# A change to a kernel

A Trainium2 kernel in raw Bass. Each change is traced through the code before it is run; then its result is given, and at the end why.

## The inputs

The reference program's inputs, by name, type and shape:

~~~text
x: float32 [8, 512, 512]
ctx_1024: float32 [8, 77, 512]
mask_Bx1xSxS2_ik1: int32 [8, 1, 512, 77]
L0_xattn_Wv: float32 [32, 32]
L0_xattn_Wk: float32 [32, 32]
L0_xattn_Wq: float32 [32, 32]
L0_xattn_Wo: float32 [512, 512]
L0_xattn_bo: float32 [512]
L0_ffn_w1: float32 [2048, 512]
L0_ffn_conv_w: float32 [2048, 1, 3]
L0_ffn_conv_b: float32 [2048]
L0_ffn_w2: float32 [512, 2048]
L1_xattn_Wq: float32 [1024, 512]
L1_xattn_bq: float32 [1024]
L1_xattn_Wk: float32 [1024, 512]
L1_xattn_bk: float32 [1024]
L1_xattn_Wv: float32 [1024, 512]
L1_xattn_bv: float32 [1024]
L1_xattn_Wo: float32 [512, 1024]
L1_ffn_moe_router: float32 [512, 8]
L1_ffn_moe_w13: float32 [8, 512, 2048]
L1_ffn_moe_w2: float32 [8, 1024, 512]
~~~

## The kernel

This version passes the check below. Parts that the changes do not touch are left out, as marked.

~~~python
from contextlib import ExitStack
import numpy as np
import concourse.bass as bass
from concourse import mybir
F32 = mybir.dt.float32
BF16 = mybir.dt.bfloat16
F16 = mybir.dt.float16
I32 = mybir.dt.int32
U32 = mybir.dt.uint32
ALU = mybir.AluOpType
ACT = mybir.ActivationFunctionType
AX = mybir.AxisListType
P = 128
B, S, D = 8, 512, 512
KEYS = 77
H = 16
TPS = S // P
NT = B * TPS
KD = D // P
BK = B * KEYS
# ... lines 21 to 27 left out
    def __init__(self, engine, sem, base=0):
        self.engine, self.sem, self.base, self.n = engine, sem, base, 0
# ... lines 30 to 33 left out
def at_least(engine, sem, value):
    if not (isinstance(value, int) and value <= 0):
        engine.wait_ge(sem, value)
# ... lines 37 to 82 left out
def context(nc, core, x_in, w, bv_row, keys0, values0, keys1_out, values1_out):
# ... lines 84 to 90 left out
    with ExitStack() as stack:
        sb = lambda name, shape, dt=F32: stack.enter_context(nc.sbuf_tensor("c_" + name, shape, dt))
        sem = stack.enter_context(Signals(nc, "c_"))
# ... lines 94 to 106 left out
        small_in = sem("small_in"); wv_in = sem("wv_in"); ctx_in = sem("ctx_in"); bv_in = sem("bv_in"); layer1_in = sem("layer1_in")
# ... lines 108 to 113 left out
        for n in (0, 1):
            for c in range(CH[n]):
                products += [("keys", n, c, 0, 512), ("keys", n, c, 512, BK)]
            for r in range(BLOCKS if n else B):
# ... lines 118 to 128 left out
        def _(sp):
            for j in range(4):
                sp.dma_start(wk4[:, j, :], w["wk0"]).then_inc(small_in, 16)
            sp.dma_start(wq[:, :], w["wq0"]).then_inc(small_in, 16)
# ... lines 133 to 142 left out
            for u, (kind, n, i, lo, hi) in enumerate(products):
# ... lines 144 to 148 left out
                elif n == 1 and kind == "values" and hi == CH[n] * P:
# ... lines 150 to 168 left out
        def _(pe):
            pe.wait_ge(small_in, 16 * 5)
# ... lines 171 to 175 left out
            for u, (kind, n, i, lo, hi) in enumerate(products):
# ... lines 177 to 181 left out
                for k in range(KD):
# ... lines 183 to 186 left out
                    elif kind == "keys":
                        last = nc.tensor.matmul(out[:, 0:hi - lo], wk[:, k, i * P:(i + 1) * P], ctx_t[:, k, lo:hi],
                                                start=(k == 0), stop=(k == KD - 1))
                    elif n == 0:
# ... lines 191 to 198 left out
        def _(act):
            act.wait_ge(ctx_in, 32)
            for u, (kind, n, i, lo, hi) in enumerate(products):
# ... lines 202 to 205 left out
                if kind == "keys":
                    target = keys[1][:, 0, i, lo:hi] if n == 1 else keys[0][:, i, lo:hi]
                    nc.scalar.activation(target, src[:, 0:hi - lo], ACT.Identity,
                                         bias=bk[:, i:i + 1] if n == 1 else 0.0).then_inc(product_copied, 1)
                else:
                    nc.scalar.activation(values[0][:, i, lo:hi], src[0:KEYS, :], ACT.Copy
# ... lines 212 to 243 left out
def attention0(nc, core, keys, values, w):
# ... lines 245 to 249 left out
    with ExitStack() as stack:
        sb = lambda name, shape, dt=F32: stack.enter_context(nc.sbuf_tensor("a0_" + name, shape, dt))
        pb = lambda name, shape, dt=F32: stack.enter_context(nc.psum_tensor("a0_" + name, shape, dt))
        sem = lambda name: stack.enter_context(nc.semaphore("a0_" + name))
# ... lines 254 to 263 left out
        bias = sb("bias", [P, NT, KEYS], BF16)
        scores = [pb(f"scores{h}", [P, 2, 512]) for h in range(2)]
        ring = [pb(f"ring{i}", [P, 512]) for i in range(3)]
        out = pb("out", [P, 512])
# ... lines 268 to 276 left out
        for step in range(-1, NT + 2):
# ... lines 278 to 281 left out
            if 0 <= step - 1 < NT:
                for q in range(ROWS_OF):
                    unit["flip", step - 1, q] = len(unit)
# ... lines 285 to 309 left out
        def _(pe):
# ... lines 311 to 332 left out
            def flip(t, q):
                u = unit["flip", t, q]
                pe.wait_ge(probs_ready, 2 * t + q // 2 + 1)
                ring_free(u)
                for c in range(CH):
                    last = nc.tensor.transpose(bank(u)[0:KEYS, c * P:(c + 1) * P],
                                               heads(e[:, t % 2, q // 2, :])[:, q % 2 * CH + c, :], core.ident[:, :])
                last.then_inc(unit_ready, 1)
            def mix(t):
                u = unit["mix", t]
                pe.wait_ge(unit_copied, unit["flip", t, ROWS_OF - 1] + 1)
# ... lines 344 to 359 left out
            for step in range(NT + 3):
# ... lines 361 to 372 left out
                if 1 <= step <= NT:
                    for q in range(ROWS_OF):
                        flip(step - 1, q)
        @block.scalar
        def _(act):
            norm_on_act(nc, act, core, variance_ready, root_ready)
            act.wait_ge(steps, NORM_STEPS)
            def norm(t):
                if t >= 2:
                    act.wait_ge(unit_ready, unit["turn", t - 2] + 1)
                nc.scalar.activation(xn[:, t % 2, :], core.x[:, t, :], ACT.Identity, bias=core.shift[:, t:t + 1],
                                     scale=core.rstd[:, t:t + 1]).then_inc(xn_made, 1)
            def turned(t):
# ... lines 386 to 389 left out
                nc.scalar.activation(xn_t[:, t % 2, :, :], bank(u)[:, :].rearrange("p (k n) -> p k n", k=KD), ACT.Copy
                                     ).then_inc(unit_copied, 1)
            def exponential(t, half):
                act.wait_ge(shifted, 2 * t + half + 1)
                nc.scalar.activation(e[:, t % 2, half, :], e[:, t % 2, half, :], ACT.Exp, scale=SCALE
                                     ).then_inc(exp_done, 1)
            def flipped(t, q):
                u = unit["flip", t, q]
# ... lines 398 to 400 left out
                nc.scalar.activation(probs_t[:, t % 2, q * CH:(q + 1) * CH, :],
                                     bank(u)[0:KEYS, :].rearrange("p (c n) -> p c n", c=CH), ACT.Copy
                                     ).then_inc(unit_copied, 1)
            def mixed(t):
# ... lines 405 to 408 left out
                nc.scalar.activation(mixed_t[:, t % 2, :, :], bank(u)[:, :].rearrange("p (c n) -> p c n", c=CH),
                                     ACT.Copy).then_inc(unit_copied, 1)
# ... lines 411 to 428 left out
        def _(dve):
            norm_on_dve(nc, dve, core, Chain(dve, steps), variance_ready, root_ready)
            def masks(b):
                nc.vector.tensor_scalar(bias[:, b * TPS:(b + 1) * TPS, :], mask[:, b * TPS:(b + 1) * TPS, :], 0, MASKED,
                                        ALU.is_equal, ALU.mult).then_inc(bias_made, 1)
            def shift(t, half):
# ... lines 435 to 437 left out
                if t >= 2:
                    dve.wait_ge(unit_ready, unit["flip", t - 2, 2 * half + 1] + 1)
                if t % TPS == 0 and half == 0:
                    dve.wait_ge(bias_made, t // TPS + 1)
                nc.vector.tensor_tensor(grouped(now), raw, bias[:, t, :].unsqueeze(1).unsqueeze(1).broadcast_to(
# ... lines 443 to 464 left out
            for step in range(NT + 4):
# ... lines 466 to 470 left out
                if step % TPS == 1 and step // TPS + 1 < B:
# ... lines 472 to 476 left out
def attention1(nc, core, plan, w):
# ... lines 478 to 491 left out
    with ExitStack() as stack:
        sb = lambda name, shape, dt=F32: stack.enter_context(nc.sbuf_tensor("a1_" + name, shape, dt))
        pb = lambda name, shape, dt=F32: stack.enter_context(nc.psum_tensor("a1_" + name, shape, dt))
        sem = lambda name: stack.enter_context(nc.semaphore("a1_" + name))
# ... lines 496 to 507 left out
        before = sb("before", [P, P], BF16)
# ... lines 509 to 552 left out
        scores = [pb(f"scores{h}", [P, 2, 512]) for h in range(2)]
        ring = [pb(f"ring{i}", [P, 512]) for i in range(3)]
        out = pb("out", [P, 512])
# ... lines 556 to 577 left out
        def turns(step):
            b, i = divmod(step, TPS)
            return range(TPS * (b + 1) + 2 * i, TPS * (b + 1) + 2 * i + 2) if i < 2 and b + 1 < B else ()
        def projections(step):
            b, i = divmod(step, TPS)
            return range(CH // 2 * (i - 2), CH // 2 * (i - 1)) if i >= 2 and b + 1 < B else ()
# ... lines 584 to 609 left out
        for step in range(STEPS):
# ... lines 611 to 618 left out
            for q in range(QUARTERS if 1 <= step <= NT else 0):
                place(("flip", step - 1, q), by_dve=False)
# ... lines 621 to 639 left out
        def _(sp):
# ... lines 641 to 645 left out
            for b in range(B):
# ... lines 647 to 654 left out
            sp.wait_ge(unit_ready, unit["query", B - 1, CH - 1] + 1)
            sp.wait_ge(scores_ready, 2 * TPS * (B - 1))
# ... lines 657 to 668 left out
        def _(pool):
# ... lines 670 to 683 left out
            def split(t):
# ... lines 685 to 688 left out
                if t == LATE:
                    pool.wait_ge(unit_ready, unit["query", B - 1, CH - 1] + 1)
# ... lines 691 to 731 left out
        def _(pe):
            def ring_free(u):
# ... lines 734 to 736 left out
                elif past >= 0:
# ... lines 738 to 805 left out
            def flip(t, q):
                u = unit["flip", t, q]
                pe.wait_ge(probs_ready, 2 * t + q // 2 + 1)
                ring_free(u)
                for c in range(PER):
                    last = nc.tensor.transpose(bank(u)[0:KEYS, c * P:(c + 1) * P],
                                               heads(e[:, t % 2, q // 2, :])[:, q % 2 * PER + c, :], core.ident[:, :])
                last.then_inc(unit_ready, 1)
            def mix(t, m):
                b = t // TPS
                u = unit["mix", t, m]
                pe.wait_ge(unit_copied, copied[unit["flip", t, 2 * m + 1]])
# ... lines 818 to 843 left out
            for step in range(STEPS):
# ... lines 845 to 860 left out
                if 1 <= step <= NT:
                    for q in range(QUARTERS):
                        flip(step - 1, q)
# ... lines 864 to 872 left out
        def _(act):
# ... lines 874 to 876 left out
            def norm(key):
# ... lines 878 to 886 left out
                nc.scalar.activation(xn[:, n % 2, :], core.x[:, t, :], ACT.Identity, bias=core.shift[:, t:t + 1],
                                     scale=core.rstd[:, t:t + 1]).then_inc(xn_made, 1)
            def route_turned(t):
# ... lines 890 to 893 left out
                nc.scalar.activation(row_t[:, :, t % 2, :], bank(u)[:, :].rearrange("p (k n) -> p k n", k=KD),
                                     ACT.Copy).then_inc(unit_copied, 1)
            def turned(t):
# ... lines 897 to 901 left out
                nc.scalar.activation(xn_t[:, 0, :, i * P:(i + 1) * P],
                                     bank(u)[:, :].rearrange("p (k n) -> p k n", k=KD), ACT.Copy
                                     ).then_inc(unit_copied, 1)
            def projected(b, c):
# ... lines 906 to 911 left out
                nc.scalar.activation(query[b % 2][:, 0, c, :], bank(u)[:, :], ACT.Identity, bias=bq[:, c:c + 1]
                                     ).then_inc(unit_copied, 1)
            def part_copy(t):
# ... lines 915 to 918 left out
                nc.scalar.activation(part_t[:, :, :], bank(u)[:, 0:2 * P].rearrange("p (i n) -> p i n", i=2), ACT.Copy
                                     ).then_inc(unit_copied, 1)
            def split_high(n):
                act.wait_ge(chunk_in[n % 2], 16 * (n // 2 + 1))
                nc.scalar.activation(weight_parts(plan, 0, n)[0], raw_chunk(n), ACT.Copy).then_inc(chunk_high, 1)
            def exponential(t, half):
                act.wait_ge(shifted, 2 * t + half + 1)
                nc.scalar.activation(e[:, t % 2, half, :], e[:, t % 2, half, :], ACT.Exp, scale=SCALE
                                     ).then_inc(exp_done, 1)
            def flipped(t, q):
                u = unit["flip", t, q]
# ... lines 930 to 932 left out
                nc.scalar.activation(probs_t[0:KEYS, t % 2, q * PER:(q + 1) * PER, :],
                                     bank(u)[0:KEYS, :].rearrange("p (c n) -> p c n", c=PER), ACT.Copy
                                     ).then_inc(unit_copied, 1)
            def mixed(t, m):
# ... lines 937 to 940 left out
                nc.scalar.activation(mixed_t[:, t % 2, 0, m * PER:(m + 1) * PER, :],
                                     bank(u)[:, :].rearrange("p (c n) -> p c n", c=PER), ACT.Copy
# ... lines 943 to 949 left out
            for k in range(KD):
                nc.scalar.activation(wq[:, 0, k, :], raw_q[:, k, :], ACT.Copy).then_inc(weights_high, 1)
# ... lines 952 to 954 left out
            for c in range(CH):
                projected(0, c)
                if c % 2:
                    if c == 1:
                        act.wait_ge(wo_in, 16)
                    nc.scalar.activation(wo[:, 0, c - 1:c + 1, :], raw_o[:, c - 1:c + 1, :], ACT.Copy
# ... lines 961 to 1007 left out
        def _(dve):
# ... lines 1009 to 1028 left out
            def shift(t, half):
# ... lines 1030 to 1034 left out
                if t >= 2:
                    dve.wait_ge(unit_ready, unit["flip", t - 2, 2 * half + 1] + 1)
# ... lines 1037 to 1184 left out
                    turned_rest(t)
                if step < NT:
                    for half in range(2):
                        invert(step, half)
                if step in norms_at and step < TAIL:
                    norms(norms_at[step])
                if 3 <= step < NT + 3:
                    add(step - 3)
                    if step + 1 in norms_at:
                        moments(norms_at[step + 1])
                if step in rows_at:
                    rows_of(rows_at[step])
                if step + 1 in norms_at and step + 1 >= TAIL:
                    norms(norms_at[step + 1])
                route(step)
                for c in projections(step):
                    projected_rest(step // TPS + 1, c)
            slots()
def ffn(nc, core, w, hidden, w1_in):
    HID = 4 * D
    HC = HID // P
    BUF = 4
    GROUPS = ((0, 5), (5, 10), (10, 14), (14, HC))
    FULL = 127.0
    SMALLEST = 1e-5
    def low_halves(a):
        return a.rearrange("p c n -> p (c n)").bitcast(F16).rearrange(
            "p (c n two) -> p c n two", c=a.shape[1], two=2)[:, :, :, 0]
    with ExitStack() as stack:
        sb = lambda name, shape, dt=F32: stack.enter_context(nc.sbuf_tensor("f_" + name, shape, dt))
        pb = lambda name, shape, dt=F32: stack.enter_context(nc.psum_tensor("f_" + name, shape, dt))
        sem = stack.enter_context(Signals(nc, "f_"))
        w1 = sb("w1", [P, KD, HID], BF16)
        w2 = sb("w2", [P, HC, D], F16)
        shared = sb("shared", [P, HC * D])
# ... lines 1220 to 1226 stand in the diff
        inv_mean = sb("inv_mean", [P, 2])
        ones = sb("ones", [P, P])
        whole = sb("whole", [P, 1])
        back = sb("back", [P, 1])
        ident_16 = sb("ident_16", [P, P], F16)
        ones_16 = sb("ones_16", [P, P], F16)
        minus = sb("minus", [P, P], F16)
        w2_sums = sb("w2_sums", [P, D], F16)
        conv_w = sb("conv_w", [P, HC, 3])
        conv_b = sb("conv_b", [P, HC])
        xn = sb("xn", [P, TPS, D])
        top = sb("top", [P, TPS])
        up = sb("up", [P, TPS])
        wide = sb("wide", [P, TPS, P])
        xq = low_halves(xn[:, :, :])
        xq_t = sb("xq_t", [P, 2, KD, S], BF16)
        down_row = sb("down_row", [P, 2, S])
        padded = sb("padded", [P, BUF, S + 2])
        tops = sb("tops", [P, 2, S])
        top2 = sb("top2", [P, TPS])
        up2 = sb("up2", [P, TPS])
        down2 = sb("down2", [P, TPS])
        up2_row = sb("up2_row", [P, S])
# ... lines 1250 to 1257 stand in the diff
        xn_made = sem("xn_made"); up_made = sem("up_made"); wide_made = sem("wide_made")
        rounding = sem("rounding")
        columns_ready = sem("columns_ready"); columns_copied = sem("columns_copied")
        front_ready = sem("front_ready"); front_copied = sem("front_copied")
        row_ready = sem("row_ready"); row_copied = sem("row_copied")
        product_ready = sem("product_ready"); scaled_down = sem("scaled_down")
        taps_made = sem("taps_made"); left_added = sem("left_added"); right_added = sem("right_added")
        hidden_made = sem("hidden_made")
        tops_made = sem("tops_made"); tops_flipped = sem("tops_flipped"); wide2_made = sem("wide2_made")
        row2_ready = sem("row2_ready"); row2_copied = sem("row2_copied")
        scaled_up = sem("scaled_up"); rounded = sem("rounded")
        hq_used = sem("hq_used"); out_added = sem("out_added")
        row_zeroed = sem("row_zeroed")
        steps = sem("steps"); norm_steps = sem("norm_steps")
        group_steps = sem("group_steps"); top_steps = sem("top_steps"); stats_made = sem("stats_made")
        block = stack.enter_context(nc.Block("ffn"))
        def iterations(engine, iteration):
            iteration(0, 0, True, False, True)
            iteration(1, 1, True, True, True)
            with engine.Fori(1, B // 2 - 1) as half:
                iteration(2 * half, 0, True, True, True)
                iteration(2 * half + 1, 1, True, True, True)
            iteration(B - 2, 0, True, True, True)
            iteration(B - 1, 1, True, True, False)
            iteration(B, 0, False, True, False)
        @block.sync
        def _(sp):
            sp.dma_start(raw[1].rearrange("p (k n) -> p k n", k=HC), w["w2_t"].rearrange("(k p) n -> p k n", p=P)
                         ).then_inc(w2_in, 16)
            sp.dma_start(conv_w[:, :, :], w["conv_w"]).then_inc(small_in, 16)
            sp.dma_start(conv_b[:, :], w["conv_b"]).then_inc(small_in, 16)
            sp.wait_ge(row_zeroed, 1)
            blocks = ROWS // P // FILLS
            for f in range(FILLS):
                sp.wait_ge(left_added, HC * f + 1)
                part = w["sorted_x"][f * blocks * P:(f + 1) * blocks * P, :]
                sp.dma_start(part.rearrange("(s p) d -> p s d", p=P),
                             zero_row[:, :].unsqueeze(1).broadcast_to([P, blocks, 2 * D])).then_inc(w["cleared"], 16)
            sp.dma_start(w["sorted_y"].rearrange("(s p) d -> p s d", p=P),
                         zero_row[:, :].bitcast(F32).unsqueeze(1).broadcast_to([P, SLOTS, D])).then_inc(w["cleared"], 16)
        @block.gpsimd
        def _(pool):
            pool.wait_ge(steps, NORM_STEPS)
            nc.gpsimd.memset(ones[:, :], 1.0).then_inc(zeroed, 1)
            nc.gpsimd.memset(whole[:, :], WHOLE).then_inc(zeroed, 1)
            nc.gpsimd.memset(back[:, :], -OFFSET).then_inc(zeroed, 1)
            nc.gpsimd.tensor_copy(ident_16[:, :], core.ident[:, :]).then_inc(zeroed, 1)
            nc.gpsimd.memset(ones_16[:, :], 1.0).then_inc(zeroed, 1)
            nc.gpsimd.memset(minus[:, :], -OFFSET / P).then_inc(zeroed, 1)
            nc.gpsimd.memset(padded[:, :, 0:1], 0.0).then_inc(zeroed, 1)
            nc.gpsimd.memset(padded[:, :, S + 1:S + 2], 0.0).then_inc(zeroed, 1)
            nc.gpsimd.memset(zero_row[:, :], 0.0).then_inc(row_zeroed, 1)
            def iteration(b, parity, has_middle, has_back, has_front):
                def scale_up(j):
                    if has_back and j < HC:
                        nc.gpsimd.tensor_tensor(hidden[:, j, :], hidden[:, j, :], up2_row[:, :], ALU.mult
                                                ).then_inc(scaled_up, 1)
                if has_back:
                    pool.wait_ge(row2_copied, b)
                scale_up(0)
                scale_up(1)
                for j in range(HC):
# ... lines 1320 to 1328 stand in the diff
                pe.wait_ge(half_summed, 2 * i + 1)
                if i == 0:
                    pe.wait_ge(first_summed, 1)
                bank = (scales_bank, out[1])[i]
                nc.tensor.matmul(bank[:, 0:1], ones[:, :], sums[:, i, 0:1], start=True, stop=False)
                nc.tensor.matmul(bank[:, 0:1], ones[:, :], sums[:, i, 1:2], start=False, stop=True
# ... lines 1335 to 1340 stand in the diff
                        last = nc.tensor.transpose(front[:, i, k * P:(k + 1) * P],
                                                   xq[:, 2 * pair + i, k * P:(k + 1) * P], ident_16[:, :])
                last.then_inc(front_ready, 1)
            def scales_row(n):
                pe.wait_ge(wide_made, n + 1)
                at_least(pe, row2_copied, n - 1)
                for i in range(TPS):
                    last = nc.tensor.matmul(scales_bank[:, i * P:(i + 1) * P], wide[:, i, :], core.ident[:, :],
                                            start=True, stop=True)
                last.then_inc(row_ready, 1)
            pe.wait_ge(zeroed, 6)
            weight_sums(0)
            pe.wait_ge(weights_made, 1)
            weight_sums(1)
            scales_row(0)
            for pair in range(TPS // 2):
                flip(0, pair)
            pe.wait_ge(front_copied, TPS // 2)
            def first(b, j, parity):
                at_least(pe, scaled_down, HC * b + j - 1)
                for k in range(KD):
                    last = nc.tensor.matmul(product[j % 2][:, :], w1[:, k, j % HC * P:(j % HC + 1) * P],
                                            xq_t[:, parity, k, :], start=(k == 0), stop=(k == KD - 1))
                last.then_inc(product_ready, 1)
            first(0, 0, 0)
            first(0, 1, 0)
            def iteration(b, parity, has_middle, has_back, has_front):
                done = b - 1
                def second(j):
                    if not has_back or j < 0:
                        return
                    if j == 0:
                        pe.wait_ge(columns_copied, 1)
                        at_least(pe, out_added, TPS * done)
                        for i in range(TPS):
                            nc.tensor.matmul(out[i][:, :], minus[:, :], w2_sums[:, :], start=True, stop=False)
                    pe.wait_ge(rounded, HC * done + j + 1)
                    for i in range(TPS):
                        last = nc.tensor.matmul(out[i][:, :], hq[:, j, i * P:(i + 1) * P], w2[:, j, :],
                                                start=False, stop=(j == HC - 1))
                    last.then_inc(hq_used, 1)
                LAG = 1
                for j in range(HC + LAG):
                    if has_middle and j + 2 < HC:
                        first(b, j + 2, parity)
                    elif has_front and HC <= j + 2 < HC + 2:
                        if j + 2 == HC:
                            pe.wait_ge(front_copied, TPS // 2 * (b + 2))
# ... lines 1389 to 1396 stand in the diff
                        column_sums = nc.tensor.matmul(out[0][:, :], ones_16[:, :], w2[:, j, :], start=(j == 0),
                                                       stop=(j == HC - 1))
                        if j == HC - 1:
# ... lines 1400 to 1406 stand in the diff
                    last.then_inc(tops_flipped, 1)
                    pe.wait_ge(wide2_made, b + 1)
                    for i in range(TPS):
                        last = nc.tensor.matmul(scales_bank[:, i * P:(i + 1) * P], wide[:, i, :],
                                                core.ident[:, :], start=True, stop=True)
                    last.then_inc(row2_ready, 1)
            iterations(pe, iteration)
        @block.scalar
        def _(act):
            norm_on_act(nc, act, core, variance_ready, root_ready)
            def normed(n, i):
                t = TPS * n + i
                at_least(act, front_ready, TPS // 2 * n)
                nc.scalar.activation(xn[:, i, :], core.x[:, t, :], ACT.Identity, bias=column(core.shift, t),
                                     scale=column(core.rstd, t)).then_inc(xn_made, 1)
            def to_whole(n, i):
                act.wait_ge(up_made, n + 1)
                nc.scalar.activation(xn[:, i, :], xn[:, i, :], ACT.Identity, bias=whole[:, :], scale=up[:, i:i + 1]
                                     ).then_inc(rounding, 1)
            def copy_row(n, parity):
                act.wait_ge(row_ready, n + 1)
                at_least(act, scaled_down, HC * (n - 1))
                nc.scalar.activation(down_row[:, parity, :], scales_bank[:, :], ACT.Copy, scale=mean[:, 0:1]
                                     ).then_inc(row_copied, 1)
            def copy_front(n, pair, parity):
                at_least(act, product_ready, HC * (n - 1))
                act.wait_ge(front_ready, TPS // 2 * n + pair + 1)
                for i in range(2):
                    t = 2 * pair + i
                    last = nc.scalar.activation(xq_t[:, parity, :, t * P:(t + 1) * P],
                                                front[:, i, :].rearrange("p (k n) -> p k n", k=KD), ACT.Identity,
                                                bias=back[:, :])
                last.then_inc(front_copied, 1)
            def sum_half(i, half, arrived, weights):
                n = HC * D // 2
                act.wait_ge(arrived, 16)
                at_least(act, half_summed, 2 * i + half - 1)
                nc.scalar.activation(weights[:, :, :].rearrange("p c n -> p (c n)").bitcast(F32),
                                     raw[i][:, half * n:(half + 1) * n], ACT.Abs,
                                     accum_out=sums[:, i, half:half + 1]).then_inc(half_summed, 1)
            sum_half(0, 1, w1_in, w1)
            act.wait_ge(zeroed, 3)
            act.wait_ge(steps, NORM_STEPS)
            for i in range(TPS):
                normed(0, i)
            for half in range(2):
                sum_half(1, half, w2_in, w2)
            for i in range(TPS):
                to_whole(0, i)
            copy_row(0, 0)
            for pair in range(TPS // 2):
                copy_front(0, pair, 0)
# ... lines 1459 to 1469 stand in the diff
                def silu(j):
                    act.wait_ge(right_added, HC * b + j + 1)
                    if has_back:
                        act.wait_ge(hq_used, HC * done + j + 1)
                    nc.scalar.activation(hidden[:, j, :], y[:, j % BUF, :], ACT.Silu).then_inc(hidden_made, 1)
                def round_up(j):
                    if has_back:
                        act.wait_ge(scaled_up, HC * done + j + 1)
                        nc.scalar.activation(hidden[:, j, :], hidden[:, j, :], ACT.Identity, bias=whole[:, :]
                                             ).then_inc(rounded, 1)
                if not has_middle:
                    for j in range(HC):
                        round_up(j)
                if has_middle:
                    for j in range(HC):
                        if j + 1 < HC or has_front:
                            taps(b, j + 1)
                        round_up(j)
                        if j > 0:
                            silu(j - 1)
                        if has_front:
                            if j in (0, 1):
                                normed(b + 1, 2 * j)
                                normed(b + 1, 2 * j + 1)
                            elif j in (4, 5):
                                to_whole(b + 1, 2 * j - 8)
# ... lines 1496 to 1503 stand in the diff
                    nc.scalar.activation(w2_sums[:, :], out[0][:, :], ACT.Copy).then_inc(columns_copied, 1)
                if has_middle:
                    act.wait_ge(row2_ready, b + 1)
                    at_least(act, scaled_up, HC * b)
                    nc.scalar.activation(up2_row[:, :], scales_bank[:, :], ACT.Copy).then_inc(row2_copied, 1)
            iterations(act, iteration)
        @block.vector
        def _(dve):
            norm_on_dve(nc, dve, core, Chain(dve, steps), variance_ready, root_ready)
            chain = Chain(dve, steps, NORM_STEPS)
            def ternary(i, arrived, weights):
                flat = weights[:, :, :].rearrange("p c n -> p (c n)")
                dve.wait_ge(arrived, 16)
                if i == 0:
                    nc.vector.tensor_reduce(sums[:, 0, 0:1], raw[0][:, 0:HC * D // 2], AX.X, ALU.add,
                                            apply_absolute_value=True).then_inc(first_summed, 1)
                dve.wait_ge(sums_ready, i + 1)
                bank = (scales_bank, out[1])[i]
                chain(nc.vector.tensor_scalar(mean[:, i:i + 1], bank[:, 0:1], 1.0 / (D * HID), SMALLEST,
                                              ALU.mult, ALU.max))
                chain(nc.vector.reciprocal(inv_mean[:, i:i + 1], mean[:, i:i + 1]))
                chain(nc.vector.tensor_scalar(raw[i], raw[i], inv_mean[:, i:i + 1], MAGIC, ALU.mult, ALU.add))
                chain(nc.vector.tensor_scalar(raw[i], raw[i], MAGIC, 1.0, ALU.subtract, ALU.min))
                nc.vector.tensor_scalar(flat, raw[i], -1.0, None, ALU.max).then_inc(weights_made, 1)
            def scales(n):
                norm = Chain(dve, norm_steps, 3 * n)
                dve.wait_ge(xn_made, TPS * (n + 1))
                at_least(dve, wide_made, n)
                at_least(dve, rounding, TPS * n)
                norm(nc.vector.tensor_reduce(top[:, :], xn[:, :, :], AX.X, ALU.max, apply_absolute_value=True))
                norm(nc.vector.tensor_scalar(top[:, :], top[:, :], SMALLEST, None, ALU.max))
                norm(nc.vector.reciprocal(up[:, :], top[:, :]))
                nc.vector.tensor_scalar(up[:, :], up[:, :], FULL, None, ALU.mult).then_inc(up_made, 1)
                at_least(dve, row2_ready, n - 1)
                nc.vector.tensor_scalar(wide[:, :, :], top[:, :].unsqueeze(2).broadcast_to([P, TPS, P]),
                                        1.0 / FULL, None, ALU.mult).then_inc(wide_made, 1)
            ternary(0, w1_in, w1)
            scales(0)
            ternary(1, w2_in, w2)
# ... lines 1543 to 1550 stand in the diff
            scale_down(0, 0, 0)
            scale_down(0, 1, 0)
            def iteration(b, parity, has_middle, has_back, has_front):
                done = b - 1
                def largest(g):
                    lo, hi = GROUPS[g]
                    chain = Chain(dve, group_steps, (2 * len(GROUPS) - 2) * b + max(2 * g - 1, 0))
                    at_least(dve, tops_flipped, b)
                    dve.wait_ge(hidden_made, HC * b + hi)
                    result = chain if g < len(GROUPS) - 1 else (lambda last: last.then_inc(tops_made, 1))
                    chain(nc.vector.tensor_reduce(tops[:, min(g, 1), :],
                                                  hidden[:, lo:hi, :].rearrange("p c n -> p n c"), AX.X, ALU.max,
                                                  apply_absolute_value=True))
                    if g > 0:
                        result(nc.vector.tensor_tensor(tops[:, 0, :], tops[:, 0, :], tops[:, 1, :], ALU.max))
                for j in range(HC):
                    if has_middle and j + 2 < HC:
                        scale_down(b, j + 2, parity)
                    elif has_front:
                        if j + 2 == HC:
                            dve.wait_ge(row_copied, b + 2)
# ... lines 1572 to 1579 stand in the diff
                            largest(g)
                    if has_front and j == 3:
                        scales(b + 1)
                if has_middle:
                    largest(len(GROUPS) - 2)
                    largest(len(GROUPS) - 1)
                def add(i):
                    if not has_back:
                        return
                    t = TPS * done + i
                    nc.vector.scalar_tensor_tensor(core.x[:, t, :], out[i][:, :], down2[:, i:i + 1],
                                                   core.x[:, t, :], ALU.mult, ALU.add).then_inc(out_added, 1)
                    dve.wait_ge(out_added, t + 1)
                    nc.vector.bn_stats(core.stats[:, t, :], core.x[:, t, :]).then_inc(stats_made, 1)
                if has_back:
                    dve.wait_ge(hq_used, HC * b)
                add(0)
                if has_middle:
                    small = Chain(dve, top_steps, 5 * b)
                    dve.wait_ge(tops_flipped, b + 1)
                    at_least(dve, row_ready, b + 1 + has_front)
                    small(nc.vector.tensor_reduce(top2[:, :], scales_bank[:, :].rearrange("p (i n) -> p i n", i=TPS),
                                                  AX.X, ALU.max))
                    small(nc.vector.tensor_scalar(top2[:, :], top2[:, :], SMALLEST, None, ALU.max))
                    small(nc.vector.reciprocal(up2[:, :], top2[:, :]))
                    small(nc.vector.tensor_scalar(up2[:, :], up2[:, :], FULL, None, ALU.mult))
                    nc.vector.tensor_copy(wide[:, :, :], up2[:, :].unsqueeze(2).broadcast_to([P, TPS, P])
                                          ).then_inc(wide2_made, 1)
                for i in range(1, TPS):
                    add(i)
                if has_middle:
                    small(nc.vector.tensor_scalar(down2[:, :], top2[:, :], mean[:, 1:2], 1.0 / FULL,
                                                  ALU.mult, ALU.mult))
            iterations(dve, iteration)
            dve.wait_ge(stats_made, NT)
PRODUCTS = ((0, 0), (0, 1), (1, 0))
# ... lines 1616 to 1621 left out
SLOTS = (2 * B * S) // P + EXPERTS - 1
REGION = B * S
# ... lines 1624 to 1664 left out
def experts(nc, core, plan, w, sorted_x, sorted_y, results):
    with ExitStack() as stack:
        sb = lambda name, shape, dt=F32: stack.enter_context(nc.sbuf_tensor("e_" + name, shape, dt))
        pb = lambda name, shape, dt=F32: stack.enter_context(nc.psum_tensor("e_" + name, shape, dt))
        sem = lambda name: stack.enter_context(nc.semaphore("e_" + name))
# ... lines 1670 to 1684 left out
        gate_up = [pb(f"gate_up{h}", [P, 2, 512]) for h in range(2)]
        out = pb("out", [P, 512])
# ... lines 1687 to 1716 left out
        def _(pool):
# ... lines 1718 to 1720 left out
            def announce():
                at_least(pool, experts_in, told[0])
# ... lines 1723 to 1822 left out
        def _(pe):
            def half_products(s, u, half, expert):
                at_least(pe, mid_made, 2 * s + half - 1)
# ... lines 1826 to 1834 left out
            def output(s, u, expert):
# ... lines 1836 to 1838 left out
                at_least(pe, out_copied, s)
# ... lines 1840 to 1858 left out
        def _(act):
            def gates(s, half):
                act.wait_ge(halves_ready, 2 * s + half + 1)
                at_least(act, mid_made, 2 * s + half - 1)
                nc.scalar.activation(gate[:, half, :], gate_up[half][:, 0, :], ACT.Silu).then_inc(gate_made, 1)
            def out_copy(s, u, last):
# ... lines 1865 to 1869 left out
                nc.scalar.activation(y_rows[:, u, :], out[:, :], ACT.Copy).then_inc(out_copied, 1)
# ... lines 1871 to 1878 left out
        def _(dve):
            def multiply(s, u, half):
                n = 2 * s + half
                dve.wait_ge(gate_made, n + 1)
                at_least(dve, mid_low, n - 1)
# ... lines 1884 to 1944 left out
def column(a, t):
    return a[:, bass.ds(t, 1)]
def program(nc, t):
    with ExitStack() as stack:
# ... lines 1949 to 1951 left out
        values1 = scratch("values1", [B, KEYS, 2 * D])
# ... lines 1953 to 1955 left out
        with ExitStack() as both:
            hidden = both.enter_context(nc.sbuf_tensor("hidden", [P, 4 * KD, S], F32))
# ... lines 1958 to 1960 left out
            with ExitStack() as first:
                keys0 = first.enter_context(nc.sbuf_tensor("keys0", [P, KD, BK], F32))
                values0 = first.enter_context(nc.sbuf_tensor("values0", [KEYS, B, D], F32))
# ... lines 1964 to 1972 left out
def layouts(i):
# ... lines 1974 to 1977 left out
    return {
        "x": c(a["x"].reshape(B * S, D)),
        "ctx_t": c(ctx.reshape(BK, D).T),
        "mask": c(a["mask_Bx1xSxS2_ik1"].reshape(B, S, KEYS)),
# ... lines 1982 to 1987 left out
        "conv_w": c(a["L0_ffn_conv_w"].reshape(-1, P, 3).transpose(1, 0, 2)),
        "conv_b": chunks(a["L0_ffn_conv_b"]),
        "router": c(a["L1_ffn_moe_router"]), "w13": c(a["L1_ffn_moe_w13"]), "w2": c(a["L1_ffn_moe_w2"]),
    }
def kernel(**inputs):
# ... lines 1993 to 1998 left out
    tensors["out"] = nc.dram_tensor("out", [B * S, D], F32, kind="ExternalOutput").ap()
    program(nc, tensors)
    done = run_bass_kernel_spmd(nc, [{"in_" + name: a for name, a in arrays.items()}], core_ids=[0])
    return np.asarray(done.results[0]["out"]).reshape(B, S, D)
~~~

## The check

Each version is built for the chip and then run in the instruction-level simulator with its race detector on. The run must end, and the outputs must be finite and agree with the reference within bounds. A version can fail by a data race, a semaphore race, a deadlock, NaN or inf, wrong values, a read of memory that it has not written, or a refusal by the build. The simulator fills memory that was never written with NaN and refuses most reads of bytes that still belong to an earlier tile.

## Change 1, to the kernel above

~~~diff
--- before.py
+++ after.py
@@ -1220,7 +1220,6 @@
         quarter = HC * D // 4
         hq = low_halves(hidden[:, :, :])
         y = shared[:, 2 * quarter:3 * quarter].rearrange("p (c n) -> p c n", c=BUF)
-        side = shared[:, 3 * quarter:].rearrange("p (c n) -> p c n", c=BUF)
         raw = (hidden[:, :, :].rearrange("p c n -> p (c n)"), shared[:, :])
         sums = sb("sums", [P, 2, 2])
         mean = sb("mean", [P, 2])
@@ -1250,8 +1249,9 @@
         zero_row = sb("zero_row", [P, 2 * D], BF16)
         product = [pb(f"product{i}", [P, 512]) for i in range(2)]
         out = [pb(f"out{i}", [P, 512]) for i in range(TPS)]
-        front = pb("front", [P, 2, 512], F16)
         scales_bank = pb("scales_bank", [P, 512])
+        front = scales_bank[:, :].bitcast(F16).rearrange("p (i n) -> p i n", i=2)
+        middle = pb("middle", [P, 512])
         w2_in = sem("w2_in"); small_in = sem("small_in"); zeroed = sem("zeroed")
         first_summed = sem("first_summed"); half_summed = sem("half_summed"); sums_ready = sem("sums_ready"); weights_made = sem("weights_made")
         variance_ready = sem("variance_ready"); root_ready = sem("root_ready")
@@ -1320,9 +1320,11 @@
                     scale_up(j + 2)
                     if has_middle:
                         pool.wait_ge(left_added, HC * b + j + 1)
-                        nc.gpsimd.tensor_tensor(y[:, j % BUF, :], y[:, j % BUF, :], side[:, j % BUF, :], ALU.add
-                                                ).then_inc(right_added, 1)
-            iterations(pool, iteration)
+                        nc.gpsimd.scalar_tensor_tensor(y[:, j % BUF, :], padded[:, j % BUF, 2:S + 2],
+                                                       conv_w[:, j, 2:3], y[:, j % BUF, :], ALU.mult, ALU.add
+                                                       ).then_inc(right_added, 1)
+            for b in range(B + 1):
+                iteration(b, b % 2, b < B, b > 0, b + 1 < B)
         @block.tensor
         def _(pe):
             def weight_sums(i):
@@ -1335,6 +1337,7 @@
                                  ).then_inc(sums_ready, 1)
             def flip(n, pair):
                 pe.wait_ge(rounding, TPS * n + 2 * pair + 2)
+                pe.wait_ge(row_copied, n + 1)
                 at_least(pe, front_copied, TPS // 2 * n + pair)
                 for i in range(2):
                     for k in range(KD):
@@ -1389,8 +1392,8 @@
                         first(b, j + 2, 1 - parity)
                     if has_front and j == 7:
                         scales_row(b + 1)
-                    if has_front and j in (8, 11):
-                        flip(b + 1, j // 11)
+                    if has_front and j in (9, 12):
+                        flip(b + 1, j // 12)
                     second(j - LAG)
                     if not has_back and j < HC:
                         pe.wait_ge(weights_made, 2)
@@ -1400,7 +1403,10 @@
                             column_sums.then_inc(columns_ready, 1)
                 if has_middle:
                     pe.wait_ge(tops_made, b + 1)
-                    at_least(pe, row_copied, b + 1 + has_front)
+                    if has_front:
+                        pe.wait_ge(front_copied, TPS // 2 * (b + 2))
+                    else:
+                        at_least(pe, row2_copied, b)
                     for i in range(TPS):
                         last = nc.tensor.transpose(scales_bank[:, i * P:(i + 1) * P], tops[:, 0, i * P:(i + 1) * P],
                                                    core.ident[:, :])
@@ -1459,11 +1465,10 @@
             act.wait_ge(small_in, 32)
             def taps(b, j):
                 act.wait_ge(scaled_down, HC * b + j + 1)
-                at_least(act, hidden_made, HC * b + j + 1 - BUF)
-                nc.scalar.activation(y[:, j % BUF, :], padded[:, j % BUF, 1:S + 1], ACT.Identity,
-                                     bias=column(conv_b, j % HC), scale=conv_w[:, j % HC, 1:2])
-                nc.scalar.activation(side[:, j % BUF, :], padded[:, j % BUF, 2:S + 2], ACT.Copy,
-                                     scale=conv_w[:, j % HC, 2:3]).then_inc(taps_made, 1)
+                at_least(act, left_added, HC * b + j)
+                nc.scalar.activation(middle[:, :], padded[:, j % BUF, 1:S + 1], ACT.Identity,
+                                     bias=column(conv_b, j % HC), scale=conv_w[:, j % HC, 1:2]
+                                     ).then_inc(taps_made, 1)
             taps(0, 0)
             def iteration(b, parity, has_middle, has_back, has_front):
                 done = b - 1
@@ -1496,8 +1501,8 @@
                                 to_whole(b + 1, 2 * j - 7)
                             elif j == 8:
                                 copy_row(b + 1, 1 - parity)
-                            elif j in (9, 12):
-                                copy_front(b + 1, j // 12, 1 - parity)
+                            elif j in (10, 13):
+                                copy_front(b + 1, j // 13, 1 - parity)
                     silu(HC - 1)
                 if not has_back:
                     act.wait_ge(columns_ready, 1)
@@ -1543,8 +1548,7 @@
             dve.wait_ge(zeroed, 8)
             def scale_down(b, j, parity):
                 dve.wait_ge(product_ready, HC * b + j + 1)
-                at_least(dve, taps_made, HC * b + j + 1 - BUF)
-                at_least(dve, left_added, HC * b + j + 1 - BUF)
+                at_least(dve, right_added, HC * b + j + 1 - BUF)
                 nc.vector.tensor_tensor(padded[:, j % BUF, 1:S + 1], product[j % 2][:, :], down_row[:, parity, :],
                                         ALU.mult).then_inc(scaled_down, 1)
             dve.wait_ge(row_copied, 1)
@@ -1572,8 +1576,9 @@
                         scale_down(b, j + 2, 1 - parity)
                     if has_middle:
                         dve.wait_ge(taps_made, HC * b + j + 1)
+                        at_least(dve, hidden_made, HC * b + j + 1 - BUF)
                         nc.vector.scalar_tensor_tensor(y[:, j % BUF, :], padded[:, j % BUF, 0:S],
-                                                       conv_w[:, j, 0:1], y[:, j % BUF, :], ALU.mult, ALU.add
+                                                       conv_w[:, j, 0:1], middle[:, :], ALU.mult, ALU.add
                                                        ).then_inc(left_added, 1)
                     for g in range(len(GROUPS) - 2):
                         if has_middle and j == GROUPS[g][1] + 2:
~~~

### Trace

1. The hunks in order.
- The `side` view of `shared` is gone.
- `front` was its own PSUM bank. It becomes an F16 view of `scales_bank`, and `middle` [P, 512] F32 is added in PSUM.
- Pool: `right_added` now comes from a `scalar_tensor_tensor` over `padded`, `conv_w` and `y`. The pool loop is unrolled over b = 0..B.
- PE `flip` gains a wait on `row_copied`, and the flips move from j = 8, 11 to j = 9, 12.
- PE waits before the `tops` transposes change to `front_copied` or `row2_copied`.
- ACT `taps` writes `middle` once and waits on `left_added`.
- ACT `copy_front` moves from j = 9, 12 to j = 10, 13.
- DVE `scale_down` waits on `right_added` only.
- DVE left tap gains a `hidden_made` wait and reads `middle`.

2. PSUM space. `product` takes 2 banks, `out` 4 (TPS = 4), `scales_bank` 1 and `middle` 1, which makes 8. Before, `front` (2*512*2 = 2048 bytes) was the eighth. `scales_bank[:, :].bitcast(F16)` is [P, 1024], and with i=2 it becomes [P, 2, 512], so every index `front[:, i, k*P:(k+1)*P]` stays inside the bank. SBUF does not grow.

3. Is the F16 view legal under the PE? The transposes take F16 `xq` and `ident_16` and write F16. The Trainium skill (PSUM) says a 2-byte transpose writes pairs as words, lands right for even aligned runs, and clears the bank's written bits. Runs here are 128 elements at multiples of 256 bytes. The clearing hurts only an open accumulation group. The groups in this bank are `start=True, stop=True`, except `weight_sums(0)`, which ends with `stop=True` long before any flip. Closed.

4. Who owns `scales_bank` at startup? `weight_sums(0)` writes column 0. DVE reads it for `mean`, later giving `weights_made` 1, on which PE waits before `weight_sums(1)` and `scales_row(0)`. `flip(0, 0)` waits `rounding` 2 and `row_copied` 1. ACT issues `to_whole(0, *)` and then `copy_row(0, 0)`, which needs only `row_ready` 1, so this does not block. `flip(0, 1)` waits `front_copied` 1, and PE then waits for 2 before `first(0, 0, 0)`.

5. Ownership in a middle trip, b = 3. `scales_row(4)` at j = 7 waits `row2_copied` 3, the copy made at the end of b = 2. `flip(4, 0)` at j = 9 waits `row_copied` 5, which is the copy of n = 4. `flip(4, 1)` waits `front_copied` 9, which is pair 0 of n = 4. The `tops` transposes wait `front_copied` 2*5 = 10, so both fronts have left the bank. Then `wide2_made` 4 follows the DVE reduction, and row2 overwrites. No reader meets a writer.

6. Last trip, b = 7, `has_front` False: is `row2_copied` 7 enough? The last uses before it are row 7 and front 7 in b = 6, finished before that trip's `tops` transposes, and then row2 of b = 6, whose copy is the seventh. Nothing in b = 7 touches the bank earlier. Enough.

7. `middle` is a single buffer. `taps(b, j)` waits `left_added` HC*b + j, meaning the read for j-1 is complete. The left tap waits `taps_made` HC*b + j + 1. At (0, 0) `at_least` skips value 0, and nothing earlier in `ffn` used the bank. `taps(b, 16)` waits HC*b + 16, the left tap of j = 15. ACT write and DVE read alternate, so the collision the Trainium skill (PSUM) warns about cannot arise.

8. `padded` reuse. `scale_down(b, j)` waits `right_added` HC*b + j - 3, the pool op for j-4. That op waited `left_added` for j-4, and the left tap waited `taps_made` for j-4. All three readers are done, so the two removed waits are covered through the chain.

9. `y` reuse. The left tap at j waits `hidden_made` HC*b + j - 3, so `silu(j-4)` has read the slot. Pool waits `left_added`, and `silu` waits `right_added`. First write against `raw[1]`: DVE writes `y` only after its own `ternary(1)`, and `taps_made` 1 comes after `scaled_down` 1, which DVE issued behind it. ACT's absolute sums of `raw[1]` were ordered by `sums_ready`. Closed.

10. New pool reads. `conv_w` arrives by `small_in`, which pool does not wait on. ACT does `act.wait_ge(small_in, 32)` before `taps(0, 0)`. Then `taps_made`, `left_added` and pool follow, so the data is ordered. Column S+1 of `padded` is pool's own memset, and `dve.wait_ge(zeroed, 8)` precedes the chain that leads back to pool. Each core reads its own partitions.

11. Is the pool op legal? All tensors are SBUF F32, the scalar is [P, 1] F32, and no PSUM operand is present. The Trainium skill does not say whether GpSimd has this two-op form; a refusal remains a small residual risk. On DVE, `middle` is the only PSUM input beside `padded`, within the one-PSUM-input rule. ACT writing F32 to PSUM is legal. The result is padded0*w0 + (padded1*w1 + b) + padded2*w2, the same sum as before.

12. Unrolled pool loop. For b = 0, 1..7, 8 the flags are (T,F,T), (T,T,T) up to b = 6, (T,T,F) at 7 and (F,T,F) at 8. These equal what `iterations` passes. `parity` is not used in the body of the pool's `iteration`.

13. Could the tighter waits close a cycle around j = 9? PE at j = 9 issues `first(b, 11)` and then waits for ACT's `copy_row` at j = 8. ACT there needs `taps(b, 9)`: left tap 8, which sits behind `scale_down(b, 10)`, product 11, issued by PE at j = 8. It also needs `silu(7)`: `hq_used` HC*done + 8, given by `second(7)` at PE j = 8. Both precede the PE wait.

14. At j = 12 PE waits `front_copied` for pair 0, from ACT j = 10. ACT needs left tap 10 (product 13, PE j = 10) and `silu(9)` (`second(9)`, PE j = 10). DVE `largest(1)` at j = 12 waits `hidden_made` 10, which is that same `silu(9)`, reachable with DVE past j = 10. Closed.

15. At j = 14 PE waits `front_copied` 2(b+2), from ACT j = 13. ACT needs left tap 13 behind `scale_down(b, 15)`, product 16, PE j = 13. `silu(12)` needs `second(12)`, also PE j = 13. ACT j = 14 then needs left tap 14 behind the next block's product 17, which PE issues right after its wait. ACT j = 15 needs product 18 from PE j = 15, behind `second(13)` at PE j = 14, which came after `round_up(13)`. No cycle.

16. Block boundary. `scale_down(b, 4)` needs the pool's first right tap of b, behind `row2_copied` b. ACT makes that at the end of b-1 from `tops_made` and `wide2_made`, which DVE issued in b-1. It does not wait on DVE in b.

17. Weighing. The riskiest new access is the F16 transpose into `scales_bank`, closed by `pe.wait_ge(row_copied, n + 1)` on entry and the `front_copied` wait before `tops`. The single-buffered `middle` closes by `left_added`. No fault was found. What is left is the build's acceptance of the pool instruction, so the forecast is a pass.

Verdict before the run: it passes the check (chance of passing: 82 in 100).

### Result

The version was refused by the build.

~~~text
ValueError: I-4830: Engine Pool is invalid for TensorScalarPtr instruction. Must be DVE. A scalar_tensor_tensor runs only on the Vector engine (DVE), and the compiler refuses the program. Use nc.vector.scalar_tensor_tensor
  line 1972, in program: ffn(nc, core, dict(t, sorted_x=sorted_x, sorted_y=sorted_y, cleared=cleared), hidden, w1_in)
  line 1298, in ffn: @block.gpsimd
  line 1327, in _: iteration(b, b % 2, b < B, b > 0, b + 1 < B)
  line 1323, in iteration: nc.gpsimd.scalar_tensor_tensor(y[:, j % BUF, :], padded[:, j % BUF, 2:S + 2],
~~~

## Trying a fix

Step 11 left this refusal open: the build rejects I-4830, a TensorScalarPtr on Pool, made by `nc.gpsimd.scalar_tensor_tensor` at line 1323. The right tap must move to DVE, which has the form and needs no second buffer; a wait on `left_added` must order its read of `y` there.

~~~diff
--- before.py
+++ after.py
@@ -1319,9 +1319,4 @@
                 for j in range(HC):
                     scale_up(j + 2)
-                    if has_middle:
-                        pool.wait_ge(left_added, HC * b + j + 1)
-                        nc.gpsimd.scalar_tensor_tensor(y[:, j % BUF, :], padded[:, j % BUF, 2:S + 2],
-                                                       conv_w[:, j, 2:3], y[:, j % BUF, :], ALU.mult, ALU.add
-                                                       ).then_inc(right_added, 1)
             for b in range(B + 1):
                 iteration(b, b % 2, b < B, b > 0, b + 1 < B)
@@ -1581,4 +1576,8 @@
                                                        conv_w[:, j, 0:1], middle[:, :], ALU.mult, ALU.add
                                                        ).then_inc(left_added, 1)
+                        dve.wait_ge(left_added, HC * b + j + 1)
+                        nc.vector.scalar_tensor_tensor(y[:, j % BUF, :], padded[:, j % BUF, 2:S + 2],
+                                                       conv_w[:, j, 2:3], y[:, j % BUF, :], ALU.mult, ALU.add
+                                                       ).then_inc(right_added, 1)
                     for g in range(len(GROUPS) - 2):
                         if has_middle and j == GROUPS[g][1] + 2:
~~~

Both taps now run on DVE, the second after `left_added`; `right_added` keeps one increment per j, so `silu` and `scale_down` wait on the same counts. Pool loses its pacing by `left_added`, but `row2_copied` still opens each trip of `scale_up`, and ACT rewrites `up2_row` only after `scaled_up` HC * b. No memory is added. The remaining risk is a fault in the shared `scales_bank` that the refusal hid. Chance of passing: 85 in 100.

The patched version passed the check.

The patched version passed, so the refusal is cured; it was not run on a chip. The run does not test the dropped `left_added` wait on Pool alone. The right tap leaves Pool for DVE; the shared bank, `middle` and the dropped `side` stay. "must move to DVE" is too strong: before the change, ACT made this product and Pool only added it.

## Why change 1 failed

An instruction form can be limited to particular engines, and the build then refuses it on any other, whatever memory and dtype its operands have. The rule that `scalar_tensor_tensor` runs only on DVE comes from the message. No semaphore, slot or value is involved. Before the change, ACT made the `side` product and Pool did only a `tensor_tensor` add, so the question did not arise.

On a chip. The build refuses this version, so no program exists and nothing reaches a chip.

The trace in hindsight. Step 11 reached the deciding instruction and called a refusal "a small residual risk". The operands' memory and dtype were checked, but the form itself was left open. The printed code gave a warning: the Pool block of `ffn` used `memset`, `tensor_copy` and `tensor_tensor`, while every `scalar_tensor_tensor` printed before the change stood on `nc.vector`, and the old code spent an ACT pass and the `side` buffer to leave Pool a plain add. That does not prove the rule, but it made the risk larger than step 11 allowed. Step 17 named the F16 transpose as the riskiest access instead, while conceding that the Pool instruction was open.

Step 11 also worded the DVE operands badly: `padded` is in SBUF, so `middle` is the only PSUM input. Step 1 says that `scale_down` waits on `right_added` only, but it keeps its wait on `product_ready`. The patched version keeps the shared bank and `middle`, whose ordering steps 5 and 7 trace rightly. With the right tap on DVE, the dependence of step 16 on Pool's first right tap is gone.

To carry over. When a change moves an operation to another engine, check that the engine accepts that instruction form, apart from its operands: `scalar_tensor_tensor` is refused on Pool and must be issued on the Vector engine.
